# A change to a kernel

A Trainium2 kernel in Tile. Each change is traced through the code before it is run; then its result is given, and at the end why.

## The inputs

The reference program's inputs, by name, type and shape:

~~~text
L0_attn_x: float32 [8, 1024, 256]
L0_attn_W_kv_down: float32 [256, 128]
L0_attn_W_k_up: float32 [128, 256]
L0_attn_W_v_up: float32 [128, 256]
L0_attn_W_q: float32 [256, 256]
L0_attn_W_q_rope: float32 [256, 32]
L0_attn_W_k_rope: float32 [128, 32]
L0_attn_W_o: float32 [256, 256]
L0_ffn_wqkv: float32 [2, 256, 1536]
L0_ffn_q_scale: float32 [2, 64]
L0_ffn_k_scale: float32 [2, 64]
L0_ffn_wo: float32 [2, 512, 256]
L0_ffn_ln_g: float32 [2, 256]
L0_ffn_ln_b: float32 [2, 256]
L0_ffn_w1: float32 [2, 256, 1364]
L0_ffn_b1: float32 [2, 1364]
L0_ffn_w2: float32 [2, 682, 256]
L0_ffn_b2: float32 [2, 256]
~~~

## The kernel

This version passes the check below. Parts that the changes do not touch are left out, as marked.

~~~python
import itertools
import math
from contextlib import ExitStack
import numpy as np
import concourse.bass as bass
import concourse.tile as tile
from concourse import mybir
from concourse._compat import with_exitstack
from concourse.masks import make_identity
F32 = mybir.dt.float32
AF = mybir.ActivationFunctionType
ALU = mybir.AluOpType
AX = mybir.AxisListType
PSUM = bass.MemoryType.PSUM
P = 128
D = 256
T = 1024
NT = T // P
# ... lines 19 to 21 left out
NH, HD, DR = 16, 16, 32
NPAIR = NH // 2
KD = HD + DR
VW = HD + 1
SCALE = 1.0 / math.sqrt(HD + DR)
QS = -SCALE
LOW, HIGH = 1e-30, 1e10
TURN = 1e17
DEPTH, HEADS, DH, WINDOW = 2, 8, 64, 128
INNER = HEADS * DH
HID = int(D * 4 * 2 / 3)
HCH = [(i, min(P, HID - i)) for i in range(0, HID, P)]
NHC = len(HCH)
CH = 512
NCH = T // CH
class Evacuate:
    def __init__(self, nc, pattern):
        self.nc, self.pattern, self.n = nc, pattern, 0
    def __call__(self, out, in_):
# ... lines 41 to 44 left out
        else:
            self.nc.scalar.copy(out, in_)
# ... lines 47 to 74 left out
):
    nc = tc.nc
    B = x.shape[0]
    const = ctx.enter_context(tc.tile_pool(name="const", bufs=1))
    dram = ctx.enter_context(tc.tile_pool(name="dram", bufs=1, space=bass.MemoryType.DRAM))
    ident = const.tile([P, P], F32, name="ident")
    make_identity(nc, ident)
    half = const.tile([P, 16], F32, name="half")
    nc.gpsimd.memset(half, -0.5)
    x2d = [dram.tile([P, NT, D], F32, tag=f"x2d{b}", name=f"x2d{b}") for b in range(B)]
# ... lines 85 to 88 left out
    def norm_some(xt, n, dst, off, wide, tag, small, psum, evac, b):
# ... lines 90 to 92 left out
            nc.vector.bn_stats(st, xt[:, t, :])
            nc.vector.bn_aggr(mv[:, t, :], st)
        ve = small.tile([P, n], F32, tag="ve", name=f"ve{b}")
        nc.vector.tensor_scalar(ve, mv[:, :, 1], EPS, None, ALU.add)
        rstd = small.tile([P, n], F32, tag="rstd", name=f"rstd{b}")
        rsqrt(rstd, ve, n)
        for g in range(n // 4):
            xn = wide.tile([P, 4, D], F32, tag=tag, name=f"xn{b}_{g}")
            for i in range(4):
                t = 4 * g + i
                nc.vector.tensor_scalar(
                    xn[:, i, :], xt[:, t, :], mv[:, t, 0:1], rstd[:, t : t + 1], ALU.subtract, ALU.mult
                )
            for c in range(2):
                ps = psum.tile([P, 512], F32, tag="mm", name=f"psn{b}_{g}_{c}")
                for i in range(4):
                    nc.tensor.transpose(ps[:, i * P : (i + 1) * P], xn[:, i, c * P : (c + 1) * P], ident)
                evac(dst[:, c, off + g * 512 : off + (g + 1) * 512], ps)
    def mla(ctx: ExitStack, verdict):
        wp = ctx.enter_context(tc.tile_pool(name="w_mla", bufs=1))
        p1 = ctx.enter_context(tc.tile_pool(name="p1", bufs=1))
        even = ctx.enter_context(tc.tile_pool(name="even", bufs=1))
        xp = ctx.enter_context(tc.tile_pool(name="x_mla", bufs=3))
        odd = ctx.enter_context(tc.tile_pool(name="odd", bufs=1))
        late = ctx.enter_context(tc.tile_pool(name="late", bufs=1))
        small = ctx.enter_context(tc.tile_pool(name="small1", bufs=2))
        pscore = ctx.enter_context(tc.tile_pool(name="pscore", bufs=2, space=PSUM))
        pacc = ctx.enter_context(tc.tile_pool(name="pacc", bufs=1, space=PSUM))
        psum = ctx.enter_context(tc.tile_pool(name="psum1", bufs=2, space=PSUM))
        of = (even, odd)
        on_v, on_a = Evacuate(nc, "v"), Evacuate(nc, "a")
        HALF = [slice(n * 512, (n + 1) * 512) for n in range(2)]
        def load_x(b):
            xt = xp.tile([P, NT, D], F32, tag="x", name=f"x{b}")
            for g in range(2):
                nc.sync.dma_start(
                    xt[:, 4 * g : 4 * g + 4, :],
# ... lines 130 to 135 stand in the diff
        wqrope = wp.tile([P, 2, DR], F32, name="wqrope")
        wkrope = wp.tile([P, DR], F32, name="wkrope")
        nc.scalar.dma_start(wqrope, W_q_rope.rearrange("(c p) d -> p c d", p=P))
        nc.scalar.dma_start(wkrope, W_k_rope)
        tab = wp.tile([P, 2, T], F32, name="tab")
        nc.scalar.dma_start(tab, rope_tab)
        wqnat = wp.tile([P, 2, D], F32, name="wqnat")
        nc.sync.dma_start(wqnat, W_q.rearrange("(c p) d -> p c d", p=P))
        wknat = wp.tile([P, D], F32, name="wknat")
        nc.sync.dma_start(wknat, W_k_up)
        wv = wp.tile([P, D], F32, name="wv")
        nc.sync.dma_start(wv, W_v_up)
        wout = late.tile([P, 2, D], F32, name="wout")
        nc.sync.dma_start(wout, W_o.rearrange("(c p) d -> p c d", p=P))
        wqr = wp.tile([P, 2, P], F32, name="wqr")
        wkr = wp.tile([P, 1, P], F32, name="wkr")
        HR = DR // 2
        for dst, src, plain in ((wqr, wqrope, (1, 1, 0, 0)), (wkr, wkrope.unsqueeze(1), (1, 0, 1, 0))):
            for n, same in enumerate(plain):
                for a in range(2):
# ... lines 156 to 172 stand in the diff
            nc.gpsimd.memset(t[:, :, : NH * VW].rearrange("p t (h d) -> p t h d", d=VW)[..., HD:], 1.0)
            nc.gpsimd.memset(t[:, :, NH * VW :], 1.0)
            vs.append(t)
        ers = [late.tile([P, 1280 + 2048 * c], F32, name=f"er{c}") for c in range(2)]
        most = wp.tile([P, B * 12], F32, name="most")
        least = wp.tile([P, B * 12], F32, name="least")
# ... lines 179 to 184 stand in the diff
                b = self.b
                if part == 0:
                    if n == 0:
                        self.found = []
                    self.mv = small.tile([P, 4, 2], F32, tag="mv", name=f"mv{b}_{n}")
                mv = self.mv
                st = small.tile([P, 2, 6], F32, tag="bnst", name=f"bnst{b}_{n}_{part}")
                for i in range(2):
                    nc.vector.bn_stats(st[:, i], self.x[:, 4 * n + 2 * part + i, :])
                for i in range(2):
                    nc.vector.bn_aggr(mv[:, 2 * part + i, :], st[:, i])
                if part == 0:
                    return
                ve = small.tile([P, 4], F32, tag="ve", name=f"ve{b}_{n}")
                nc.vector.tensor_scalar(ve, mv[:, :, 1], EPS, None, ALU.add)
                rstd = small.tile([P, 4], F32, tag="rstd", name=f"rstd{b}_{n}")
                rsqrt(rstd, ve, 4)
                self.found.append((mv, rstd))
            def normalise(self, n, part):
                mv, rstd = self.found[n]
                if part == 0:
                    if n == 0:
                        self.xn = []
                    self.xn.append(p1.tile([P, 4, D], F32, tag="xn", name=f"xn{self.b}_{n}", bufs=3))
                xn = self.xn[n]
                for i in (2 * part, 2 * part + 1):
                    nc.vector.tensor_scalar(
                        xn[:, i, :], self.x[:, 4 * n + i, :], mv[:, i, 0:1], rstd[:, i : i + 1],
                        ALU.subtract, ALU.mult,
                    )
            def turn(self, n):
                if n == 0:
                    self.xnT = p1.tile([P, 2, T], F32, tag="xnT", name=f"xnT{self.b}")
# ... lines 218 to 269 stand in the diff
                )
# ... lines 271 to 284 stand in the diff
                if q0 == kb * P:
                    nc.gpsimd.affine_select(
                        out=er[:, :P], in_=er[:, :P], pattern=[[1, P]],
                        compare_op=ALU.is_ge, fill=0.0, base=0, channel_multiplier=-1,
                    )
            def start(self):
                b = self.b
# ... lines 292 to 338 stand in the diff
                    self.onat[:, 4 * c : 4 * c + 4, 4 * g : 4 * g + 4, :], ps[:, :, :, :HD],
# ... lines 340 to 400 stand in the diff
        line, done = [], []
        with tc.manual_schedule(engines={E.PE, E.DVE, E.Activation, E.Pool}):
            for b in range(B + 1):
                for step in range(len(units) if b < B else 9):
# ... lines 405 to 425 stand in the diff
        nc.vector.tensor_scalar(ok[:, 1, :], least, 1 / TURN, None, ALU.is_ge)
        verdict.add(ok.rearrange("p m n -> p (m n)"), "turn")
    ST = CH // P
    NF = HID // P
    FULL = NF * P
    REST = HID - FULL
    def local(ctx: ExitStack, verdict):
        wa = ctx.enter_context(tc.tile_pool(name="w_att", bufs=1))
        small = ctx.enter_context(tc.tile_pool(name="small3", bufs=4))
        px = ctx.enter_context(tc.tile_pool(name="l_x", bufs=3))
        pxT = ctx.enter_context(tc.tile_pool(name="l_xT", bufs=2))
        p1 = ctx.enter_context(tc.tile_pool(name="l1", bufs=1))
        p2 = ctx.enter_context(tc.tile_pool(name="l2", bufs=2))
        ppair = [ctx.enter_context(tc.tile_pool(name="pair0", bufs=1, space=PSUM))]
        psum = ctx.enter_context(tc.tile_pool(name="psum3", bufs=3, space=PSUM))
        ppair.append(ctx.enter_context(tc.tile_pool(name="pair1", bufs=1, space=PSUM)))
        pacc = ctx.enter_context(tc.tile_pool(name="pacc3", bufs=1, space=PSUM))
        evac = Evacuate(nc, "a")
        ones = p1.tile([P, 32], F32, name="ones_l")
        nc.gpsimd.memset(ones, 1.0)
        rest_hid = p1.tile([P, CH], F32, name="rest_hid")
        nc.gpsimd.memset(rest_hid, 0.0)
        nc.gpsimd.memset(rest_hid[32:64], 1.0)
        stats = p1.tile([P, 2, B * DEPTH * NT], F32, name="stats")
        xs = [dram.tile([P, NT, D], F32, tag=f"xs{b}", name=f"xs{b}") for b in range(B)]
        ys = [dram.tile([T + 1, D], F32, tag=f"y{i}", name=f"y{i}") for i in range(3)]
        zero = p1.tile([1, P], F32, name="zero")
        nc.gpsimd.memset(zero, 0.0)
        for y in ys:
            nc.sync.dma_start(y[0:1, P:], zero)
        H = DH // 2
        def load_attention(l):
            w = {}
            w["qkv"] = wa.tile([P, 2, 3 * INNER], F32, tag="qkv", name=f"l_qkv{l}")
            nc.sync.dma_start(w["qkv"], wqkv[l].rearrange("(c p) e -> p c e", p=P))
            for name, src in (("cos", xpos_cos), ("sin", xpos_sin)):
                w[name] = wa.tile([P, NT, 2, DH], F32, tag=name, name=f"l_{name}{l}")
                nc.scalar.dma_start(w[name], src)
                f = wa.tile([P, 2, DH], F32, tag=f"f{name}", name=f"l_f{name}{l}")
                for i, sc_ in enumerate((q_scale, k_scale)):
# ... lines 466 to 470 left out
                nc.vector.tensor_tensor(
                    w[name], w[name], f.unsqueeze(1).to_broadcast([P, NT, 2, DH]), ALU.mult
                )
            return w
        def load_o(l):
            w = wa.tile([P, 4, D], F32, tag="o", name=f"l_o{l}")
# ... lines 477 to 484 left out
        def load_mlp(l):
# ... lines 486 to 488 left out
            w["2"] = wa.tile([P, NF + 1, D], F32, tag="2", name=f"l_2{l}")
# ... lines 490 to 508 left out
            with nc.allow_non_contiguous_dma(reason="columns of biases, once"):
# ... lines 510 to 521 left out
        def load_x2(b, n):
            xt = p1.tile([P, ST, D], F32, tag="x2", name=f"x2_{b}_{n}")
            nc.sync.dma_start(xt, x2d[b][:, ST * n : ST * n + ST])
            return xt
        def statistics(t, key):
# ... lines 527 to 532 left out
            nc.vector.tensor_scalar(ve, mv[:, :, 1], EPS, None, ALU.add)
# ... lines 534 to 536 left out
        def normalise(t, found):
            mv, rstd = found
            for i in range(ST):
                nc.vector.tensor_scalar(
                    t[:, i, :], t[:, i, :], mv[:, i, 0:1], rstd[:, i : i + 1], ALU.subtract, ALU.mult
                )
        def turn(dst, off, t, key, w=None):
            for c in range(2):
                ps = psum.tile([P, CH], F32, tag="mm", name=f"pst{key}_{c}")
                for i in range(ST):
                    nc.tensor.transpose(ps[:, i * P : (i + 1) * P], t[:, i, c * P : (c + 1) * P], ident)
                if w is None:
                    evac(dst[:, c, off : off + CH], ps)
                else:
                    nc.scalar.activation(
                        dst[:, c, off : off + CH], ps, AF.Identity, scale=w["gain"][:, c : c + 1],
                        bias=w["shift"][:, c : c + 1],
                    )
        def stream(b, l):
            xs_ = px.tile([P, NT, D], F32, tag="xs", name=f"xs{b}_{l}")
            parts = [slice(ST * n, ST * n + ST) for n in range(NCH)]
            for part in parts:
                nc.sync.dma_start(xs_[:, part], (xs if l else x2d)[b][:, part])
            yield
            if l == 0:
                found = [statistics(xs_[:, part], f"s{b}_{n}") for n, part in enumerate(parts)]
            yield
            if l == 0:
                for part, f in zip(parts, found):
                    normalise(xs_[:, part], f)
            yield
            xT = pxT.tile([P, 2, T + 1], F32, tag="xT", name=f"xT{b}_{l}")
            nc.gpsimd.memset(xT[:, 1, 0:1], 0.0)
            for n in range(NCH):
                turn(xT, 1 + n * CH, xs_[:, parts[n]], f"s{b}_{l}_{n}")
                yield xs_, xT
        qT = p1.tile([P, 4, T], F32, name="qT")
        pairs = [pool.tile([P, 4, 2 * P], F32, name=f"pair{i}") for i, pool in enumerate(ppair)]
# ... lines 575 to 577 left out
        class Pass:
            def __init__(self, n, l, b, w, x_, xT):
                self.n, self.l, self.b, self.w, self.x_, self.xT = n, l, b, w, x_, xT
                self.y = ys[n % 3]
                self.hs, self.rot, self.vs, self.kTs, self.pts, self.oTs = {}, {}, {}, {}, {}, {}
# ... lines 583 to 586 left out
            def qk(self, i):
# ... lines 588 to 599 left out
                nc.vector.tensor_tensor(t1, qk, A[:, i].unsqueeze(2).to_broadcast([P, 2, HEADS, DH]), ALU.mult)
                t2 = p1.tile([P, 2, HEADS, DH], F32, tag="t2", name=f"t2{key}")
                for lo, hi in ((0, H), (H, 0)):
                    nc.vector.tensor_tensor(
                        t2[:, :, :, lo : lo + H], qk[:, :, :, hi : hi + H],
                        S[:, i, :, lo : lo + H].unsqueeze(2).to_broadcast([P, 2, HEADS, H]), ALU.mult,
                    )
                ss = small.tile([P, 2, HEADS], F32, tag="ss", name=f"ss{key}")
                nc.vector.tensor_reduce(ss, sq, AX.X, ALU.add)
# ... lines 609 to 611 left out
                nc.gpsimd.tensor_tensor(t1, t1, t2, ALU.add)
                nc.gpsimd.tensor_tensor(t1, t1, rn.unsqueeze(3).to_broadcast([P, 2, HEADS, DH]), ALU.mult)
                self.rot[i] = t1
            def v(self, i):
                key = self.key(i)
                pv = psum.tile([P, INNER], F32, tag="mm", name=f"pv{key}")
# ... lines 618 to 623 left out
            def transposes(self, i):
                key = self.key(i)
                self.kTs[i] = p1.tile([P, 4, P], F32, tag="kT", name=f"kT{key}", bufs=2)
                r = self.rot.pop(i)
                for n, dst in ((0, qT[:, :, i * P : (i + 1) * P]), (1, self.kTs[i])):
                    ps = psum.tile([P, 4, P], F32, tag="mm", name=f"psq{key}_{n}")
                    flat = r[:, n].rearrange("p h d -> p (h d)")
                    for c in range(4):
                        nc.tensor.transpose(ps[:, c, :], flat[:, c * P : (c + 1) * P], ident)
                    evac(dst, ps)
            def scores(self, i):
                n = 2 if i + 1 < NT else 1
                kT = self.kTs.pop(i)
                self.pts[i] = []
                for g in range(2):
                    key = f"{self.key(i)}_{g}"
                    flat = next(turns)
                    for c in range(2):
                        for j in range(2):
                            rows = slice(64 * j, 64 * j + DH)
                            for t in range(4):
                                keys = slice(32 * t, 32 * t + 32)
                                q0, q1 = 32 * t, min(32 * t + 32 + P, n * P)
                                nc.tensor.matmul(
                                    flat[keys, 2 * j + c, q0:q1], kT[rows, 2 * g + c, keys],
                                    qT[rows, 2 * g + c, i * P + q0 : i * P + q1], start=True, stop=True,
                                )
                    pt = p1.tile([P, 4, 2 * P], F32, tag="pt", name=f"pt{key}", bufs=5)
                    nc.scalar.activation(pt[:, :, : n * P], flat[:, :, : n * P], AF.Exp, scale=-1.0)
                    nc.gpsimd.affine_select(
                        out=pt[:, :, :P], in_=pt[:, :, :P], pattern=[[0, 4], [1, P]],
                        compare_op=ALU.is_ge, fill=0.0, base=0, channel_multiplier=-1,
                    )
                    if n == 2:
                        nc.gpsimd.affine_select(
                            out=pt[:, :, P:], in_=pt[:, :, P:], pattern=[[0, 4], [-1, P]],
                            compare_op=ALU.is_ge, fill=0.0, base=0, channel_multiplier=1,
                        )
                    self.pts[i].append(pt)
            def values(self, i):
                key, vs, pts, oTs = self.key(i), self.vs, self.pts, self.oTs
                blocks = [(i - 1, P)] if i else []
                blocks.append((i, 0))
                o = pacc.tile([P, 2, 2, P], F32, tag="acc", name=f"o{key}")
                s = psum.tile([P, 2, P], F32, tag="mm", name=f"s{key}")
                for g in range(2):
                    for a in range(3):
                        for m, off in blocks:
                            for j in range(4):
                                h = 4 * g + j
                                rows = slice(32 * j, 32 * j + 32)
                                if a < 2:
                                    left = vs[m][:, h * DH + a * 32 : h * DH + a * 32 + 32]
                                nc.tensor.matmul(
                                    o[rows, g, a, :] if a < 2 else s[rows, g, :],
                                    left if a < 2 else ones,
                                    pts[m][g][:, 2 * (j % 2) + j // 2, off : off + P],
                                    start=(m == blocks[0][0]), stop=(m == i),
                                )
                rs = p2.tile([P, 2, P], F32, tag="lrs", name=f"rs{key}")
                nc.vector.reciprocal(rs, s)
                if i % 2 == 0:
                    oTs[i // 2] = p2.tile([P, 4, 2 * P], F32, tag="oT", name=f"oT{key}")
                at = self.n * NT + i
                nc.vector.tensor_reduce(stats[:, 1, at : at + 1], s, AX.XY, ALU.add)
                nc.vector.tensor_tensor(
                    oTs[i // 2][:, :, (i % 2) * P : (i % 2 + 1) * P].rearrange("p (g a) q -> p g a q", g=2),
                    o, rs.unsqueeze(2).to_broadcast([P, 2, 2, P]), ALU.mult,
                )
                nc.vector.tensor_reduce(stats[:, 0, at : at + 1], rs, AX.XY, ALU.add)
                if i:
                    del vs[i - 1], pts[i - 1]
            def output(self, n):
                oT = self.oTs.pop(n)
                x_, y, key = self.x_, self.y, f"{self.b}_{self.l}"
                two = slice(2 * n, 2 * n + 2)
                ps = psum.tile([P, 2, D], F32, tag="mm", name=f"psw{key}_{n}")
                for i in range(2):
                    for c in range(4):
                        nc.tensor.matmul(
                            ps[:, i, :], oT[:, c, i * P : (i + 1) * P], self.w["o"][:, c, :],
                            start=(c == 0), stop=(c == 3),
                        )
                nc.vector.tensor_tensor(x_[:, two], ps, x_[:, two], ALU.add)
                rows = slice(2 * n * P, (2 * n + 2) * P)
                nc.sync.dma_start(y[rows, :P].rearrange("(t p) d -> p t d", p=P), x_[:, two, :P])
                rows = slice(2 * n * P + 1, (2 * n + 2) * P + 1)
                nc.sync.dma_start(y[rows, P:].rearrange("(t p) d -> p t d", p=P), x_[:, two, P:])
                m, o = divmod(2 * n + 2, ST)
                if o == 0:
                    self.hs[m - 1] = p2.tile([P, ST, D], F32, tag="h", name=f"h{key}_{m - 1}")
                    rows = slice((m - 1) * CH, m * CH)
                    nc.sync.dma_start(self.hs[m - 1], y[rows].rearrange("(t p) d -> p t d", p=P))
# ... lines 717 to 733 left out
        def mlp():
# ... lines 735 to 741 left out
            for k, (q, n) in enumerate(chunks):
# ... lines 743 to 746 left out
                    ps = psum.tile([P, CH], F32, tag="mm", name=f"ag{key}_{i}")
# ... lines 748 to 773 left out
                for g in range(ST // 2):
                    two = slice(ST * n + 2 * g, ST * n + 2 * g + 2)
                    ps = psum.tile([P, 2, D], F32, tag="mm", name=f"psy{key}_{g}")
                    for t in range(2):
                        cols = slice((2 * g + t) * P, (2 * g + t + 1) * P)
# ... lines 779 to 782 left out
                    part = slice(ST * n + 2 * g, ST * n + 2 * g + 2)
                    if l + 1 < DEPTH:
                        nc.sync.dma_start(xs[b][:, part], x_[:, part])
                    else:
                        rows = slice(n * CH + 2 * g * P, n * CH + (2 * g + 2) * P)
# ... lines 788 to 808 left out
        for _ in range(3 + NCH):
# ... lines 810 to 812 left out
        units = mlp()
# ... lines 814 to 820 left out
        with tc.manual_schedule(engines={E.PE, E.DVE, E.Activation, E.Pool}):
            for step in range(windows + LAG):
# ... lines 823 to 830 left out
                late = step < windows and n and i == 0 and b == 0
# ... lines 832 to 860 left out
    def general_mla(ctx: ExitStack):
        wp = ctx.enter_context(tc.tile_pool(name="w_mla", bufs=1))
        xp = ctx.enter_context(tc.tile_pool(name="x_mla", bufs=2))
        p1 = ctx.enter_context(tc.tile_pool(name="p1", bufs=1))
        p2 = ctx.enter_context(tc.tile_pool(name="p2", bufs=2))
        small = ctx.enter_context(tc.tile_pool(name="small1", bufs=4))
        psum = ctx.enter_context(tc.tile_pool(name="psum1", bufs=3, space=PSUM))
# ... lines 868 to 877 left out
        wkvd = wp.tile([P, 2, P], F32, name="wkvd")
# ... lines 879 to 883 left out
        wq = wp.tile([P, 2, NPAIR, P], F32, name="wq")
        wk = wp.tile([P, NPAIR, P], F32, name="wk")
# ... lines 886 to 888 left out
        with nc.allow_non_contiguous_dma(reason="weights, once"):
            for c in range(2):
                rows = slice(c * P, (c + 1) * P)
# ... lines 892 to 914 left out
        wv = wp.tile([P, D], F32, name="wv")
        nc.sync.dma_start(wv, W_v_up)
        wout = wp.tile([P, 2, D], F32, name="wout")
        nc.sync.dma_start(wout, W_o.rearrange("(c p) d -> p c d", p=P))
        mask = wp.tile([P, T], F32, name="mask")
# ... lines 920 to 924 left out
        def rope(dst, wa, wb, rhs, scale, name):
            k = len(rhs)
            for n in range(2):
                cols = slice(n * 512, (n + 1) * 512)
                parts = []
                for w, tab, s in ((wa, cosT, "a"), (wb, sinT, "b")):
                    ps = psum.tile([P, 512], F32, tag="mm", name=f"ps{name}{s}{n}")
# ... lines 932 to 937 left out
        for b in range(B):
            xnT = p2.tile([P, 2, T], F32, tag="xnT", name=f"xnT{b}")
            norm_transposed(xt, xnT, 0, p2, "xn", small, psum, evac, f"a{b}")
            ckvT = p2.tile([P, T], F32, tag="ckvT", name=f"ckvT{b}")
            for n in range(2):
                cols = slice(n * 512, (n + 1) * 512)
                ps = psum.tile([P, 512], F32, tag="mm", name=f"psc{b}_{n}")
# ... lines 945 to 947 left out
            rq = p2.tile([P, T], F32, tag="rq", name=f"rq{b}")
            rope(rq, [wqa[:, 0, :], wqa[:, 1, :]], [wqb[:, 0, :], wqb[:, 1, :]],
                 [xnT[:, 0, :], xnT[:, 1, :]], QS, f"q{b}_")
            rk = p2.tile([P, T], F32, tag="rk", name=f"rk{b}")
# ... lines 952 to 954 left out
                ps = psum.tile([P, 512], F32, tag="mm", name=f"psv{b}_{g}")
# ... lines 956 to 963 left out
            for pr in range(NPAIR):
                qp = p2.tile([P, T], F32, tag="qp", name=f"qp{b}_{pr}")
                kp = p2.tile([P, T], F32, tag="kp", name=f"kp{b}_{pr}")
                for n in range(2):
                    cols = slice(n * 512, (n + 1) * 512)
                    ps = psum.tile([P, 512], F32, tag="mm", name=f"psk{b}_{pr}_{n}")
                    nc.tensor.matmul(ps, wk[:, pr, :], ckvT[:, cols], start=True, stop=True)
                    nc.vector.tensor_tensor(kp[:, cols], ps, rk[:, cols], ALU.add)
                    ps = psum.tile([P, 512], F32, tag="mm", name=f"psq{b}_{pr}_{n}")
# ... lines 973 to 977 left out
                acc = psum.tile([P, NT, 2, HD], F32, tag="acc", name=f"acc{b}_{pr}", bufs=1)
                sums = small.tile([P, NT, 2], F32, tag="sums", name=f"sums{b}_{pr}")
                for qt in range(NT):
                    nk = (qt + 1) * P
                    scs = []
                    for j in range(2):
                        rows = slice(64 * j, 64 * j + KD)
                        sc = psum.tile([P, T], F32, tag="big", name=f"sc{b}_{pr}_{qt}_{j}", bufs=2)
# ... lines 986 to 991 left out
                    for j, sc in enumerate(scs):
                        h = 2 * pr + j
                        key = f"{b}_{h}_{qt}"
                        pt = p2.tile([P, T], F32, tag="p", name=f"p{key}", bufs=3)
# ... lines 996 to 1006 left out
                            ps = psum.tile([P, 512], F32, tag="mm", name=f"pst{key}_{g0}")
# ... lines 1008 to 1025 left out
            for t in range(NT):
                ps = psum.tile([P, 512], F32, tag="mm", name=f"pso{b}_{t}")
                for c in range(2):
                    nc.tensor.transpose(ps[:, c * P : (c + 1) * P], onat[:, t, c * P : (c + 1) * P], ident)
                oT = p2.tile([P, 2, P], F32, tag="oT", name=f"oT{b}_{t}")
                evac(oT.rearrange("p c t -> p (c t)"), ps[:, :D])
                ps = psum.tile([P, 512], F32, tag="mm", name=f"psx{b}_{t}")
# ... lines 1033 to 1086 left out
    def general_local(ctx: ExitStack):
        p1 = ctx.enter_context(tc.tile_pool(name="f1", bufs=1))
        p2 = ctx.enter_context(tc.tile_pool(name="f2", bufs=2))
        p3 = ctx.enter_context(tc.tile_pool(name="f3", bufs=3))
        small = ctx.enter_context(tc.tile_pool(name="small2", bufs=4))
        psum = ctx.enter_context(tc.tile_pool(name="psum2", bufs=3, space=PSUM))
        evac = Evacuate(nc, "va")
        mask = p1.tile([P, 2, WINDOW], F32, name="mask2")
# ... lines 1095 to 1115 left out
        def window(l, b, w, xT, before):
# ... lines 1117 to 1126 left out
            pv = psum.tile([P, INNER], F32, tag="mm", name=f"pv{key}")
# ... lines 1128 to 1154 left out
            for i, pool in ((0, p2), (1, p3)):
                ps = psum.tile([P, 4, P], F32, tag="mm", name=f"psq{key}_{i}")
                flat = rot[:, i].rearrange("p h d -> p (h d)")
# ... lines 1158 to 1166 left out
            acc = psum.tile([P, HEADS, DH], F32, tag="acc", name=f"acc{key}", bufs=1)
            sums = small.tile([P, HEADS], F32, tag="wsums", name=f"sums{key}")
            for g in range(2):
                sc = psum.tile([P, 4, 2, WINDOW], F32, tag="big", name=f"sc{key}_{g}", bufs=2)
# ... lines 1171 to 1189 left out
                    ps = psum.tile([P, 4, P], F32, tag="mm", name=f"pst{key}_{g}_{i0}")
# ... lines 1191 to 1210 left out
                oT = p1.tile([P, 4, CH], F32, tag="oT", name=f"oT{b}_{l}_{n}")
                for i in range(CH // P):
                    kv, o = window(l, b, n * (CH // P) + i, xT, kv)
                    ps = psum.tile([P, 4, P], F32, tag="mm", name=f"pso{b}_{l}_{n}_{i}")
# ... lines 1215 to 1219 left out
                    ps = psum.tile([P, CH], F32, tag="mm", name=f"psw{b}_{l}_{n}_{m}")
# ... lines 1221 to 1233 left out
                mu = psum.tile([P, CH], F32, tag="mm", name=f"mu{key}")
# ... lines 1235 to 1241 left out
                var = psum.tile([P, 4], F32, tag="mm", name=f"var{key}")
# ... lines 1243 to 1255 left out
                rb = psum.tile([P, CH], F32, tag="mm", name=f"rb{key}")
# ... lines 1257 to 1278 left out
                    ps = psum.tile([P, CH], F32, tag="mm", name=f"psy{key}_{o}")
# ... lines 1280 to 1296 left out
                ps = psum.tile([P, 2, D], F32, tag="mm", name=f"psf{b}_{g}")
# ... lines 1298 to 1337 left out
    with tc.tile_pool(name="psum_v", bufs=1, space=PSUM) as psum:
        ps = psum.tile([1, 1], F32, name="psbad")
        nc.tensor.matmul(ps, bad, column, start=True, stop=True)
        nc.vector.tensor_copy(count, ps)
    taken = nc.values_load(count[0:1, 0:1], min_val=0, max_val=P)
    with tc.If(taken > 0):
        with ExitStack() as one:
            general_mla(one)
        with ExitStack() as weights:
# ... lines 1347 to 1349 left out
            with tc.tile_pool(name="rawtables", bufs=1) as tmp:
# ... lines 1351 to 1368 left out
    scale = base[None, :] ** ((t.astype(np.float64) - T // 2) / (WINDOW // 2))[:, None]
# ... lines 1370 to 1373 left out
    for tab in (c2, s2):
# ... lines 1375 to 1384 left out
def _build(inputs):
    import concourse.bacc as bacc
    nc = bacc.Bacc("TRN2", target_bir_lowering=False, num_devices=1)
    arrays, args = {}, []
    for name, a in [(n, inputs[n]) for n in _INS] + list(_tables().items()):
        a = np.ascontiguousarray(a)
        arrays[f"in_{name}_dram"] = a
        args.append(
            nc.dram_tensor(f"in_{name}_dram", a.shape, mybir.dt.from_np(a.dtype), kind="ExternalInput").ap()
# ... lines 1394 to 1404 left out
~~~

## The check

Each version is built for the chip and then run in the instruction-level simulator with its race detector on. The run must end, and the outputs must be finite and agree with the reference within bounds. A version can fail by a data race, a semaphore race, a deadlock, NaN or inf, wrong values, a read of memory that it has not written, or a refusal by the build. The simulator fills memory that was never written with NaN and refuses most reads of bytes that still belong to an earlier tile. Tile gives a tile its slot at its first write; tiles of one tag take their slots in the order in which the code first writes them, while other ready work may be reordered; a deadlock over slots is found when the kernel is built. The race detector takes semaphore waits and drains, with what follows from them, as order. Queue order serves between TensorE's matmuls and transposes, except in the row-tile case below; on another engine it does not order a compute instruction's write after an earlier compute instruction's read, whatever the distance. It also counts as data races, when nothing orders them, two engines on one PSUM bank and 32-partition quadrant, reads included; two matmuls from different row tiles of one tiling mode into one bank and quadrant; and two Pool instructions in which different Q7 cores both read or both write the same 16 partitions, the cores being counted from each operand's start partition. A wait on an engine's compute instruction covers its earlier compute instructions. Most reads of SBUF or PSUM bytes last written under another tensor's name are refused, padding included.

## Change 1, to the kernel above

~~~diff
--- before.py
+++ after.py
@@ -130,6 +130,10 @@
                     x[b, g * 512 : (g + 1) * 512].rearrange("(t p) d -> p t d", p=P),
                 )
             return xt
+        def times(out, w, rhs, start, stop):
+            nc.tensor.matmul(out, w, rhs, start=start, stop=stop)
+        def flip(out, t):
+            nc.tensor.transpose(out, t, ident)
         first = load_x(0)
         wkvd = wp.tile([P, 2, P], F32, name="wkvd")
         nc.scalar.dma_start(wkvd, W_kv_down.rearrange("(c p) d -> p c d", p=P))
@@ -156,17 +160,21 @@
                     lo = (a if same else 1 - a) * HR
                     nc.scalar.copy(dst[:, :, n * DR + a * HR : n * DR + a * HR + HR], src[:, :, lo : lo + HR])
         wq = wp.tile([P, 2, 2, 4, 2, HD], F32, name="wq")
-        wk = wp.tile([P, 2, 2, 4, 2, HD], F32, name="wk")
-        nc.gpsimd.memset(wk, 0.0)
+        wk = wp.tile([P, 2, 4, 2, HD], F32, name="wk")
+        mask = wp.tile([P, 2], F32, name="mask")
+        for e in range(2):
+            nc.vector.tensor_reduce(
+                mask[:, e : e + 1], ident.rearrange("p (r e d) -> p r e d", e=2, d=HD)[:, :, e, :], AX.XY, ALU.add
+            )
         for m in range(2):
             for e in range(2):
                 cols = slice(128 * m + 64 * e, 128 * m + 64 * e + 64)
                 nc.scalar.copy(
                     wq[:, :, m, :, e, :], wqnat[:, :, cols].rearrange("p c (r d) -> p c r d", d=HD)
                 )
-                nc.scalar.copy(wk[:, m, e, :, e, :], wknat[:, cols].rearrange("p (r d) -> p r d", d=HD))
+                nc.scalar.copy(wk[:, m, :, e, :], wknat[:, cols].rearrange("p (r d) -> p r d", d=HD))
         wq = wq.rearrange("p c m r e d -> p c m (r e d)")
-        wk = wk.rearrange("p m e r f d -> p (m e) (r f d)")
+        wk = wk.rearrange("p m r e d -> p m (r e d)")
         vs = []
         for i in range(2):
             t = of[i].tile([P, NT, NH * VW + 32 - VW], F32, name=f"v{i}")
@@ -179,6 +187,7 @@
         class Batch:
             def __init__(self, b):
                 self.b = b
+                self.sums = {}
             def load(self):
                 self.x = load_x(self.b) if self.b else first
             def statistics(self, n, part):
@@ -218,52 +227,56 @@
                 for c in range(2):
                     ps = psum.tile([P, 512], F32, tag="mm", name=f"psn{self.b}_{n}_{c}")
                     for i in range(4):
-                        nc.tensor.transpose(
-                            ps[:, i * P : (i + 1) * P], self.xn[n][:, i, c * P : (c + 1) * P], ident
-                        )
+                        flip(ps[:, i * P : (i + 1) * P], self.xn[n][:, i, c * P : (c + 1) * P])
                     on_a(self.xnT[:, c, HALF[n]], ps)
-            def dense(self, name, ws, rhs, n):
-                ps = psum.tile([P, 512], F32, tag="mm", name=f"{name}{self.b}_{n}")
-                for c, w in enumerate(ws):
-                    nc.tensor.matmul(ps, w, rhs[c][:, HALF[n]], start=(c == 0), stop=(c == len(ws) - 1))
-                return ps
-            def down(self, n):
-                if n == 0:
+            def dense(self, name, ws, rhs, n, c):
+                if c == 0:
+                    self.sums[name, n] = psum.tile([P, 512], F32, tag="mm", name=f"{name}{self.b}_{n}")
+                ps = self.sums[name, n]
+                times(ps, ws[c], rhs[c][:, HALF[n]], c == 0, c == len(ws) - 1)
+                return self.sums.pop((name, n)) if c == len(ws) - 1 else None
+            def down(self, n, c):
+                if n == c == 0:
                     self.xnc = [self.xnT[:, 0, :], self.xnT[:, 1, :]]
                     self.ckvT = p1.tile([P, T], F32, tag="ckvT", name=f"ckvT{self.b}")
-                on_a(self.ckvT[:, HALF[n]], self.dense("psc", [wkvd[:, 0, :], wkvd[:, 1, :]], self.xnc, n))
-            def rope_q(self, n):
-                if n == 0:
+                ps = self.dense("psc", [wkvd[:, 0, :], wkvd[:, 1, :]], self.xnc, n, c)
+                if ps is not None:
+                    on_a(self.ckvT[:, HALF[n]], ps)
+            def rope_q(self, n, c):
+                if n == c == 0:
                     self.rq = p1.tile([P, T], F32, tag="rq", name=f"rq{self.b}")
-                ps = self.dense("psrq", [wqr[:, 0, :], wqr[:, 1, :]], self.xnc, n)
-                nc.vector.tensor_tensor(self.rq[:, HALF[n]], ps, tab[:, 0, HALF[n]], ALU.mult)
+                ps = self.dense("psrq", [wqr[:, 0, :], wqr[:, 1, :]], self.xnc, n, c)
+                if ps is not None:
+                    nc.vector.tensor_tensor(self.rq[:, HALF[n]], ps, tab[:, 0, HALF[n]], ALU.mult)
             def rope_k(self, n):
                 if n == 0:
                     self.rk = p1.tile([P, T], F32, tag="rk", name=f"rk{self.b}")
-                ps = self.dense("psrk", [wkr[:, 0, :]], [self.ckvT], n)
+                ps = self.dense("psrk", [wkr[:, 0, :]], [self.ckvT], n, 0)
                 nc.vector.tensor_tensor(self.rk[:, HALF[n]], ps, tab[:, 1, HALF[n]], ALU.mult)
-            def query(self, m, n):
-                if m == n == 0:
+            def query(self, m, n, c):
+                if m == 0 and n == 1 and c == 0:
                     self.q = of[self.b % 2].tile([P, 2, T], F32, tag="q", name=f"q{self.b}")
-                on_a(
-                    self.q[:, m, HALF[n]],
-                    self.dense(f"psq{m}_", [wq[:, 0, m, :], wq[:, 1, m, :]], self.xnc, n),
-                )
-            def keys(self, g):
-                if g == 0:
-                    self.k = []
-                k = of[self.b % 2].tile([P, T], F32, tag=f"k{g}", name=f"k{self.b}_{g}")
-                for n in range(2):
-                    on_a(k[:, HALF[n]], self.dense(f"psk{g}_", [wk[:, g, :]], [self.ckvT], n))
-                self.k.append(k)
+                ps = self.dense(f"psq{m}_", [wq[:, 0, m, :], wq[:, 1, m, :]], self.xnc, n, c)
+                if ps is not None:
+                    on_a(self.q[:, m, HALF[n]], ps)
+            def keys(self, m, n):
+                if n == 0:
+                    if m == 0:
+                        self.k = []
+                    for e in range(2):
+                        g = 2 * m + e
+                        self.k.append(of[self.b % 2].tile([P, T], F32, tag=f"k{g}", name=f"k{self.b}_{g}"))
+                ps = self.dense(f"psk{m}_", [wk[:, m, :]], [self.ckvT], n, 0)
+                for e in range(2):
+                    nc.scalar.activation(
+                        self.k[2 * m + e][:, HALF[n]], ps, AF.Identity, scale=mask[:, e : e + 1]
+                    )
             def value(self, g):
                 self.v = vs[self.b % 2]
                 ps = psum.tile([P, 512], F32, tag="mm", name=f"psv{self.b}_{g}")
                 for i in range(2):
                     t = 2 * g + i
-                    nc.tensor.matmul(
-                        ps[:, i * D : (i + 1) * D], self.ckvT[:, t * P : (t + 1) * P], wv, start=True, stop=True
-                    )
+                    times(ps[:, i * D : (i + 1) * D], self.ckvT[:, t * P : (t + 1) * P], wv, True, True)
                 on_v(
                     self.v[:, 2 * g : 2 * g + 2, : NH * VW].rearrange("p a (h d) -> p a h d", h=NH)[..., :HD],
                     ps.rearrange("p (a h d) -> p a h d", a=2, h=NH),
@@ -271,14 +284,16 @@
             def block(self, c, kb):
                 q0 = max(c * 512, kb * P)
                 w = (c + 1) * 512 - q0
-                at = sum(min(512, (c + 1) * 512 - i * P) for i in range(kb))
+                at = 0
+                for i in list(range(4 * c + 1)) + [4 * c + 1, 4 * c + 3, 4 * c + 2]:
+                    if i == kb:
+                        break
+                    at += (c + 1) * 512 - max(c * 512, i * P)
                 return q0, w, ers[c][:, at : at + w]
             def rotary(self, c, kb):
                 q0, w, er = self.block(c, kb)
                 ps = psum.tile([P, 512], F32, tag="mm", name=f"psR{self.b}_{c}_{kb}")
-                nc.tensor.matmul(
-                    ps[:, :w], self.rk[:, kb * P : (kb + 1) * P], self.rq[:, q0 : q0 + w], start=True, stop=True
-                )
+                times(ps[:, :w], self.rk[:, kb * P : (kb + 1) * P], self.rq[:, q0 : q0 + w], True, True)
                 n = 12 * self.b + 8 * (1 - c) + kb
                 nc.scalar.activation(er, ps[:, :w], AF.Exp, scale=SCALE, accum_out=most[:, n : n + 1])
                 nc.vector.tensor_reduce(least[:, n : n + 1], er, AX.X, ALU.min)
@@ -292,47 +307,57 @@
                 self.onat = late.tile([P, NT, NH, HD], F32, tag="onat", name=f"onat{b}")
                 self.rs = small.tile([P, NT, NH], F32, tag="rs", name=f"rs{b}")
                 self.acc = {}
-            def scores(self, c, g, kb):
-                q0, w, _ = self.block(c, kb)
-                pts = []
-                for i in range(2):
-                    key = f"{self.b}_{c}_{g}_{kb}_{i}"
-                    sc = pscore.tile([P, 2, 512], F32, tag="sc", name=f"sc{key}")
-                    for j in range(2):
-                        rows = slice(64 * i + 32 * j, 64 * i + 32 * j + 32)
+            def scores(self, key, parts):
+                two = [pscore.tile([P, 2, 512], F32, tag="sc", name=f"sc{self.b}_{key}_{i}") for i in range(2)]
+                lo = 0
+                for c, g, kb in parts:
+                    q0, w, _ = self.block(c, kb)
+                    for n in range(4):
+                        rows = slice(32 * n, 32 * n + 32)
                         nc.tensor.matmul(
-                            sc[:, j, :w], self.k[g][rows, kb * P : (kb + 1) * P],
+                            two[n // 2][:, n % 2, lo : lo + w], self.k[g][rows, kb * P : (kb + 1) * P],
                             self.q[rows, g // 2, q0 : q0 + w], start=True, stop=True,
                         )
-                    pts.append((sc, late.tile([P, 2, 512], F32, tag="pt", name=f"pt{key}", bufs=6)))
-                for sc, pt in pts:
-                    nc.scalar.activation(pt[:, :, :w], sc[:, :, :w], AF.Exp, scale=SCALE)
-                return [pt for _, pt in pts]
-            def turned(self, c, g, kb, pts):
+                    lo += w
+                pts = []
+                for i, sc in enumerate(two):
+                    pt = late.tile([P, 2, 512], F32, tag="pt", name=f"pt{self.b}_{key}_{i}", bufs=6)
+                    nc.scalar.activation(pt, sc, AF.Exp, scale=SCALE)
+                    pts.append(pt)
+                return pts
+            def turned(self, parts, pts):
+                c, g, kb = parts[0]
                 _, w, er = self.block(c, kb)
+                if len(parts) == 2 and parts[1][1] == g:
+                    er = ers[c][:, sum(512 for i in range(4 * c + 1)) :][:, :512]
+                    w = 512
                 er = er.unsqueeze(1)
                 for pt in pts:
-                    nc.vector.tensor_tensor(pt[:, :, :w], pt[:, :, :w], er.to_broadcast([P, 2, w]), ALU.mult)
-            def values(self, c, g, kb, pts):
-                q0, w, _ = self.block(c, kb)
-                if kb == 0:
-                    self.acc[g] = pacc.tile([P, 512], F32, tag=f"acc{g % 2}", name=f"acc{self.b}_{c}_{g}")
-                for n in range(4):
-                    h = 4 * g + n
-                    nc.tensor.matmul(
-                        self.acc[g][32 * n : 32 * n + 32, q0 - c * 512 :], self.v[:, kb, h * VW : h * VW + 32],
-                        pts[n // 2][:, n % 2, :w], start=(kb == 0), stop=(kb == 4 * c + 3),
-                    )
-                if kb == 4 * c + 3:
-                    oT = late.tile([P, 512], F32, tag="oaT", name=f"oaT{self.b}_{c}_{g}", bufs=2)
-                    on_a(oT, self.acc.pop(g))
-                    return oT
+                    t = pt.rearrange("p j (s w) -> p (j s) w", w=w)
+                    nc.vector.tensor_tensor(t, t, er.to_broadcast([P, 1024 // w, w]), ALU.mult)
+            def values(self, parts, pts):
+                lo, ended = 0, []
+                for c, g, kb in parts:
+                    q0, w, _ = self.block(c, kb)
+                    if kb == 0:
+                        self.acc[g] = pacc.tile([P, 512], F32, tag=f"acc{g % 2}", name=f"acc{self.b}_{c}_{g}")
+                    for n in range(4):
+                        h = 4 * g + n
+                        nc.tensor.matmul(
+                            self.acc[g][32 * n : 32 * n + 32, q0 - c * 512 :],
+                            self.v[:, kb, h * VW : h * VW + 32], pts[n // 2][:, n % 2, lo : lo + w],
+                            start=(kb == 0), stop=(kb == 4 * c + 3),
+                        )
+                    lo += w
+                    if kb == 4 * c + 3:
+                        oT = late.tile([P, 512], F32, tag="oaT", name=f"oaT{self.b}_{c}_{g}", bufs=2)
+                        on_a(oT, self.acc.pop(g))
+                        ended.append((c, g, oT))
+                return ended
             def finished(self, c, g, oT):
                 ps = psum.tile([P, 4, 4, 32], F32, tag="mm", name=f"pst{self.b}_{c}_{g}")
                 for i in range(4):
-                    nc.tensor.transpose(
-                        ps[:, i].rearrange("p h d -> p (h d)"), oT[:, i * P : (i + 1) * P], ident
-                    )
+                    flip(ps[:, i].rearrange("p h d -> p (h d)"), oT[:, i * P : (i + 1) * P])
                 r = self.rs[:, 4 * c : 4 * c + 4, 4 * g : 4 * g + 4]
                 nc.vector.reciprocal(r, ps[:, :, :, HD])
                 nc.vector.tensor_tensor(
@@ -340,61 +365,81 @@
                     r.unsqueeze(3).to_broadcast([P, 4, 4, HD]), ALU.mult,
                 )
             def out_turn(self, t):
-                if t == 0:
-                    self.oTs = {}
+                if t == 4:
+                    self.oTs, self.adds = {}, {}
+                elif t == 0:
                     verdict(self.rs.rearrange("p t h -> p (t h)"), f"a{self.b}")
                 ps = psum.tile([P, 4, P], F32, tag="mm", name=f"pso{self.b}_{t}")
                 for i in range(4):
                     flat = self.onat[:, t + i // 2].rearrange("p h d -> p (h d)")
-                    nc.tensor.transpose(ps[:, i, :], flat[:, (i % 2) * P : (i % 2 + 1) * P], ident)
+                    flip(ps[:, i, :], flat[:, (i % 2) * P : (i % 2 + 1) * P])
                 self.oTs[t] = late.tile([P, 4, P], F32, tag="oT", name=f"oT{self.b}_{t}", bufs=2)
                 on_a(self.oTs[t], ps)
-            def out_add(self, t):
-                oT = self.oTs.pop(t)
-                ps = psum.tile([P, 2, D], F32, tag="mm", name=f"psx{self.b}_{t}")
-                for i in range(2):
-                    for c in range(2):
-                        nc.tensor.matmul(
-                            ps[:, i], oT[:, 2 * i + c, :], wout[:, c, :], start=(c == 0), stop=(c == 1)
-                        )
-                two = slice(t, t + 2)
-                nc.vector.tensor_tensor(self.x[:, two, :], ps, self.x[:, two, :], ALU.add)
-                nc.sync.dma_start(x2d[self.b][:, two], self.x[:, two, :])
+            def out_add(self, t, i):
+                if i == 0:
+                    self.adds[t] = psum.tile([P, 2, D], F32, tag="mm", name=f"psx{self.b}_{t}")
+                ps = self.adds[t]
+                for c in range(2):
+                    times(ps[:, i], self.oTs[t][:, 2 * i + c, :], wout[:, c, :], c == 0, c == 1)
+                if i == 1:
+                    del self.oTs[t], self.adds[t]
+                    two = slice(t, t + 2)
+                    nc.vector.tensor_tensor(self.x[:, two, :], ps, self.x[:, two, :], ALU.add)
+                    nc.sync.dma_start(x2d[self.b][:, two], self.x[:, two, :])
         beside = {}
         def at(step, who, name, *args):
             beside.setdefault(step, []).append((who, name, args))
-        for i in range(4):
-            at(i, 0, "rotary", 0, i)
-            at(4 + i, -1, "out_turn", 2 * i)
-            at(5 + i, -1, "out_add", 2 * i)
-        at(0, 1, "load")
-        for n in range(2):
-            for part in range(2):
-                at(9 + 2 * n + part, 1, "statistics", n, part)
-                at(12 + 2 * n + part, 1, "normalise", n, part)
-            at(16 + 2 * n, 1, "turn", n)
-            at(17 + 2 * n, 1, "down", n)
-            at(20 + n, 1, "rope_q", n)
-            for m in range(2):
-                at(22 + 2 * m + n, 1, "query", m, n)
-            at(30 + n, 1, "rope_k", n)
-        for i in range(4):
-            at(26 + i, 1, "keys", i)
-            at(40 + i, 1, "value", i)
-        for i in range(8):
-            at(32 + i, 1, "rotary", 1, i)
+        for step, who, *what in (
+            (0, 1, "load"), (0, 0, "query", 1, 1, 0), (0, 0, "query", 1, 1, 1),
+            (1, 0, "value", 2),
+            (2, 0, "keys", 1, 0),
+            (3, 0, "keys", 1, 1), (3, 1, "statistics", 0, 0),
+            (4, -1, "out_turn", 0), (4, 0, "query", 0, 0, 0), (4, 1, "statistics", 0, 1),
+            (5, 0, "query", 0, 0, 1), (5, -1, "out_turn", 2), (5, 1, "statistics", 1, 0),
+            (6, -1, "out_add", 0, 0), (6, -1, "out_add", 0, 1),
+            (7, -1, "out_add", 2, 0), (7, 1, "statistics", 1, 1),
+            (8, -1, "out_add", 2, 1), (8, 0, "value", 3),
+            (9, 0, "query", 1, 0, 0), (9, 1, "normalise", 0, 0),
+            (10, 0, "query", 1, 0, 1), (10, 0, "rotary", 0, 3), (10, 1, "normalise", 0, 1),
+            (11, 0, "rotary", 0, 0),
+            (12, 0, "rotary", 0, 2), (12, 1, "turn", 0), (12, 1, "normalise", 1, 0),
+            (13, 1, "down", 0, 0), (13, 1, "normalise", 1, 1),
+            (14, 1, "down", 0, 1),
+            (15, 0, "rotary", 0, 1),
+            (16, 1, "turn", 1),
+            (17, 1, "down", 1, 0),
+            (18, 1, "down", 1, 1), (18, 1, "rope_q", 0, 0),
+            (19, 1, "rope_q", 0, 1),
+            (20, 1, "rope_q", 1, 0), (20, 1, "rope_k", 0),
+            (21, 1, "rope_q", 1, 1),
+            (22, 1, "rope_k", 1), (22, 1, "query", 0, 1, 0),
+            (23, 1, "query", 0, 1, 1),
+            (24, 1, "keys", 0, 0), (24, 1, "value", 0),
+            (25, 1, "value", 1),
+            (26, 1, "keys", 0, 1),
+            (27, 1, "rotary", 1, 0),
+            (28, 1, "rotary", 1, 1),
+            (29, 1, "rotary", 1, 2), (29, 1, "rotary", 1, 7),
+            (30, 0, "out_turn", 4), (30, 1, "rotary", 1, 3),
+            (31, 1, "rotary", 1, 6), (31, 0, "out_add", 4, 0),
+            (32, 0, "out_add", 4, 1), (32, 0, "out_turn", 6),
+            (33, 1, "rotary", 1, 4),
+            (34, 1, "rotary", 1, 5), (34, 0, "out_add", 6, 0),
+            (35, 0, "out_add", 6, 1),
+        ):
+            at(step, who, *what)
         batches = [Batch(b) for b in range(B)]
         def do(b, step, only=(-1, 0, 1)):
             for who, name, args in beside.get(step, []):
                 if who in only and 0 <= b + who < B:
                     getattr(batches[b + who], name)(*args)
-        units = [
-            (c, 2 * pair + i, kb)
-            for c in (1, 0)
-            for pair in range(2)
-            for kb in range(4 * c + 4)
-            for i in range(2)
-        ]
+        units = []
+        for c in (1, 0):
+            for g in (0, 2):
+                k0 = 4 * c
+                units += [[(c, i, kb)] for kb in range(k0 + 1) for i in (g, g + 1)]
+                units.append([(c, g, k0 + 2), (c, g + 1, k0 + 2)])
+                units += [[(c, i, k0 + 1), (c, i, k0 + 3)] for i in (g, g + 1)]
         for step in range(len(units)):
             do(-1, step)
         E = mybir.EngineType
@@ -405,21 +450,18 @@
                     if b < B:
                         if step == 0:
                             batches[b].start()
-                        line.append((batches[b], units[step], batches[b].scores(*units[step])))
+                        line.append((batches[b], units[step], batches[b].scores(step, units[step])))
                     if len(line) > 1 or b == B:
                         for bt, unit, pts in line[-2 : -1] if b < B else line[-1:] if step == 0 else []:
-                            bt.turned(*unit, pts)
-                    if len(line) > 2 or b == B:
-                        if line:
-                            bt, unit, pts = line.pop(0)
-                            oT = bt.values(*unit, pts)
-                        else:
-                            oT = None
-                        if done:
-                            bt0, args = done.pop(0)
-                            bt0.finished(*args)
-                        if oT is not None:
-                            done.append((bt, (unit[0], unit[1], oT)))
+                            bt.turned(unit, pts)
+                    ended = []
+                    if len(line) > 2 or b == B and line:
+                        bt, unit, pts = line.pop(0)
+                        ended = [(bt, e) for e in bt.values(unit, pts)]
+                    if done:
+                        bt, e = done.pop(0)
+                        bt.finished(*e)
+                    done += ended
                     do(b, step)
         ok = small.tile([P, 2, B * 12], F32, tag="okr", name="okr", bufs=1)
         nc.vector.tensor_scalar(ok[:, 0, :], most, TURN, None, ALU.is_le)
~~~

### Trace

1. Hunks in order.
- `times` and `flip` wrap matmul and transpose.
- `wk` shrinks to [P,2,4,2,HD] and loses its memset. New `mask` [P,2] is reduced from `ident`.
- `Batch.sums` is added.
- `dense`, `down`, `rope_q` and `query` split per chunk `c`, so an "mm" tile (psum1, bufs=2) lives across steps. `keys(m,n)` evacuates one PSUM tile twice on ACT.
- `block` reorders offsets in `ers[c]`.
- `scores`, `turned` and `values` take lists of parts ("sc", "pt", "acc0/1", "oaT").
- `out_turn` starts at t=4. `out_add` splits per `i`.
- A new step table and 36 units.
- The driver loop uses `ended` and `done`.

2. `mask` and `wk`. Partition p = r·32+e·16+d with r in 0..3. The reduce over (r,d) of the identity gives 1 where p has that e. The old zero-padded `wk` gave k[2m+e] nonzero only on rows (r,e,d). The new full product times the mask gives the same rows. All of `wk` is written by the four copies. Both readers of `ps` are on ACT. Values agree.

3. `block`. For c=0 the order is 0,1,3,2 with widths 512,384,128,256, so offsets are 0,512,896,1024 and the end is 1280. For c=1, kb 0..4 take 512 each, then 5 at 2560, 7 at 2944, 6 at 3072, end 3328 = 1280+2048. In `turned`, the same-g pair reads from 512·(4c+1) for 512 columns, which is kb k0+1 then k0+3, the `lo` order of `scores`. The pair [(g,k0+2),(g+1,k0+2)] has w=256, broadcast [P,4,256]. Every unit fills 512 columns, so the full-tile exp reads written bytes only.

4. Row tiles and banks in `scores`. `two[n // 2][:, n % 2]` gives row tile n its own 2 KiB bank. The second part reuses each bank from the same row tile, with start and stop both set on disjoint columns. No conflict arises.

5. Accumulators. Units per c and g pair: 2(k0+1)+3, so 13, 13, 5, 5: steps 0-12, 13-25, 26-30, 31-35. Order per g is 0..k0, k0+2, k0+1, k0+3. `start` at kb 0 covers all 512 columns of each quadrant, and `stop` is on the last. A unit ends at most one g. `values` of unit s runs at s+2, so g0 ends at 13, g1 at 14, and acc0 restarts with unit 13 at step 15, after `on_a`. `finished` runs at 14, 15, 27, 28, 32, 33, and at 1, 2 of the next batch. For b=B, step 0 pops unit 34 and step 1 unit 35, the same timing.

6. Producers before consumers, same batch.
- `q[:,0,HALF1]` at 23 of the previous round, read at 0. `q[:,1,HALF1]` at 0, read at 13. HALF0 at 5 and 10, read at 26 and 31.
- k0/k1 at 24 and 26, k2/k3 at 2 and 3, read from 13.
- `v` tiles 4,5 at step 1; kb4 is unit 8, values at 10. Tiles 6,7 at step 8; unit 10 values at 12.
- `ers[1]` for b+1 is written from step 27. The last c=1 `turned` (unit 25) is at 26.
- `ers[0]` is written at 10-15. The previous batch's unit 35 was turned at step 0. First read at 27.
- `xnT` of b is last read at 10, `turn` of b+1 is at 12. `ckvT` is last read at 8; the new one is first written at 14. `rq`/`rk` are last read at 15, replaced at 19 and 20.
All close on program order.

7. `onat` and `rs`. `out_turn` 4 and 6 at steps 30 and 32 need the c=1 `finished` at 28. `out_turn` 0 and 2 at 4 and 5 need the c=0 `finished` at 2. `onat{b+1}` is first written at 14, after the last read at 5. `verdict` at t=0 comes after all of `rs` is written. "oT" with two slots: oT6 is freed at 35, oT0 at 4, oT2 at 5, freed at 6 and 8. "x" has three slots: b-1 until 8, b, b+1.

8. Do the long-lived "mm" tiles fit two slots under the manual order? Within a step `finished` precedes `do`. Held tiles are followed step by step.
- 4: pso0 is evacuated, psq0_0 is held. 5: it completes before pso2.
- 6: psx0 completes in the step. 7: psx2 held. 8: completes, then psv3.
- 9: psq1_0 held, closed at 10.
- 13: psc0 held. 14: `finished` uses the other slot, then psc0 closes. 15: pst, then psR.
- 17: psc1 held. 18: closes, psrq0 held. 19: closes.
- 20: psrq1 held, psrk0 in the other slot, read by DVE at once. 21: closes.
- 22: psrk1, then psq0_1 held. 23: closes.
- 31: psR6, psx4 held. 32: pst in the other slot, psx4 closes, pso6.
- 34: psR5, psx6 held. 35: closes.
At most one tile is held while another is allocated. The scheduler takes slots from a free pool, so the transient tile waits only on the slot whose reader precedes it in the order. At 14 and 32 the tile allocated just before the held one (psn0_1, psR6) was already read. At 20, psrq1 takes psc1's slot and psrk0 takes psrq0's, read at 19. No step allocates twice while one tile is held, so strict alternation would fit as well. No cycle is found.

9. Interleaved accumulation groups. A held group sits in its own bank, and two live tiles never share one. The Trainium skill's page "PSUM — Partial Sum Buffer" states that `first_mm` clears bits only in its own bank. In `out_add`, i=0 finishes its group before i=1 starts in that bank; the cleared bits leave the data of i=0 readable, and nothing accumulates there again.

10. Slots for `q` and `k`. q{b+1} (step 23) uses the other parity pool; its previous owner b-1 ended a round earlier. k2/k3 of b are written at step 2, last used by b-2. "pt" holds three units of two tiles in six slots: scores of step s allocate while s-1 and s-2 are unread, exactly six. Unit s-3 was consumed at s-1.

11. Prologue and tail. `do(-1, step)` runs only who=1 work for batch 0; every such call depends on who=1 work alone (`self.k` gets k0,k1 at 24). For b=B nine steps cover `out_add` at 8. `most`/`least` columns 12b+kb and 12b+8+kb are all written: eight for c=1, four for c=0. SBUF shrinks through `wk`. The bodies of `verdict` and `Evacuate` are left out.

12. Weighing. No fault was found. The riskiest new access is the "mm" tile held across steps with two slots, at 20 and 32; it is closed by `(21, 1, "rope_q", 1, 1)` and `(32, 0, "out_add", 4, 1)` coming before any third allocation. Second is the ACT activation with a pointer scale from `mask`, a form ScalarE accepts. The forecast is a pass, with a slot deadlock as the remaining risk.

Verdict before the run: it passes the check (chance of passing: 82 in 100).

### Result

The version passed the check. It also gave the right result on a Trainium2 chip.

## Why change 1 passed

A near version deadlocked:

~~~text
DeadlockException: Deadlock detected!
Tile x3_2306 (needed by I-2307, InstDMACopy from kernel.py::128) is waiting for a slot of tag 'x' of pool 'x_mla' (bufs=3); all of that tag's slots are held by x0_107, x1_330, x2_1290.
Tile pso0_2_1444 (needed by I-1445, InstMatmult from kernel.py::136) is waiting for a slot of tag 'mm' of pool 'psum1' (bufs=2); all of that tag's slots are held by psq0_1_0_1414, psx0_0_1441.
If the tiles on a line above must be live at the same time, raise bufs= for their tag or give some of them another tag.
  line 1444, in kernel: nc, arrays = _build(inputs)
  line 1439, in _build: with tile.TileContext(nc) as tc:
~~~

From that version to this one:

~~~diff
--- before.py
+++ after.py
@@ -396,6 +396,6 @@
             (3, 0, "keys", 1, 1), (3, 1, "statistics", 0, 0),
             (4, -1, "out_turn", 0), (4, 0, "query", 0, 0, 0), (4, 1, "statistics", 0, 1),
-            (5, -1, "out_add", 0, 0), (5, -1, "out_turn", 2), (5, 1, "statistics", 1, 0),
-            (6, -1, "out_add", 0, 1), (6, 0, "query", 0, 0, 1),
+            (5, 0, "query", 0, 0, 1), (5, -1, "out_turn", 2), (5, 1, "statistics", 1, 0),
+            (6, -1, "out_add", 0, 0), (6, -1, "out_add", 0, 1),
             (7, -1, "out_add", 2, 0), (7, 1, "statistics", 1, 1),
             (8, -1, "out_add", 2, 1), (8, 0, "value", 3),
@@ -422,8 +422,8 @@
             (29, 1, "rotary", 1, 2), (29, 1, "rotary", 1, 7),
             (30, 0, "out_turn", 4), (30, 1, "rotary", 1, 3),
-            (31, 0, "out_add", 4, 0), (31, 1, "rotary", 1, 6),
+            (31, 1, "rotary", 1, 6), (31, 0, "out_add", 4, 0),
             (32, 0, "out_add", 4, 1), (32, 0, "out_turn", 6),
             (33, 1, "rotary", 1, 4),
-            (34, 0, "out_add", 6, 0), (34, 1, "rotary", 1, 5),
+            (34, 1, "rotary", 1, 5), (34, 0, "out_add", 6, 0),
             (35, 0, "out_add", 6, 1),
         ):
~~~

The tight place is tag "mm" of pool `psum1`, which has `bufs=2`. Splitting `dense` and `out_add` lets a tile stay live across steps. Its last reader is traced only with the closing call (`c == len(ws) - 1`, or `i == 1`), and `tc.manual_schedule` holds the table's order. The rule comes from the code and the message: with two slots, no "mm" tile can be allocated while two are open.

The near version broke this at step 5. `(4, 0, "query", 0, 0, 0)` opened `psq0_1_0`, closed only at step 6. `(5, -1, "out_add", 0, 0)` opened `psx0_0`, also closed at step 6. Then `(5, -1, "out_turn", 2)` asked for `pso0_2`. The message names that tile waiting, and `psq0_1_0_1414` and `psx0_0_1441` as holders. The wait of `x3_2306` is likely a consequence: `x0_107` is last read by the `out_add` of step 8. The build found the deadlock, so no program resulted.

Here `(5, 0, "query", 0, 0, 1)` comes before `(5, -1, "out_turn", 2)`, so `psq0_1_0` is evacuated first, and `psx0_0` opens and closes within step 6. Over all 36 steps at most one tile is open when another is allocated, which happens at steps 14, 20 and 32.

The trace in hindsight. Step 8 decided it. Its walk of the "mm" tiles, "5: it completes before pso2" and "6: psx0 completes in the step", covers exactly the two table rows whose other order deadlocked. Step 12 placed the riskiest spot at steps 20 and 32; the near version broke at step 5. Step 8's free-pool claim about slot choice is not in the kernel's code, but its strict-alternation check made it unnecessary. Steps 7 and 11 rested on the left-out bodies of `verdict` and `Evacuate`. The result settles the slot deadlock doubt and the `scale=mask[:, e : e + 1]` operand, the latter also by the chip run.

To carry over. When a change splits one PSUM accumulation or its evacuation over several steps of a hand-ordered table, list for each step, in call order, which tiles of the tag are still open. Check that open tiles plus each new allocation stay within `bufs`.
